# Node blocks of the MLP stage regrouped so each joins rows from both graph halves, with the piece schedule and x prefetch rebuilt around them

A Trainium2 kernel in Tile, reviewed for correctness before it was run.

## The reference

~~~python
import numpy as np
import jax
import jax.numpy as jnp
def _softmax(x, axis=-1):
    return jax.nn.softmax(x, axis=axis)
def _gelu(x):
    return jax.nn.gelu(x, approximate=True)
def _silu(x):
    return jax.nn.silu(x)
def _sigmoid(x):
    return jax.nn.sigmoid(x)
def _layernorm(x, axis=-1, eps=1e-05):
    m = jnp.mean(x, axis=axis, keepdims=True)
    v = jnp.var(x, axis=axis, keepdims=True)
    return (x - m) / jnp.sqrt(v + eps)
def _scatter_add(tgt, idx, src, axis=0):
    return tgt.at[idx].add(src)
def _segment_sum(src, seg, n):
    return jax.ops.segment_sum(src, seg, n)
kernel_name = 'mk_gnn_preln_d1_gnn_r8_08bc4e'
def setup_inputs(seed: int=0):
    np.random.seed(seed)
    _w = jnp.asarray
    def _rec_inputs():
        import jax
        import jax.numpy as jnp
        _gk = jax.random.key(seed)
        x = -0.0003713 + 1 * jax.random.normal(jax.random.fold_in(_gk, 1), (12500, 128), jnp.float32)
        _s = jax.random.randint(jax.random.fold_in(_gk, 2), (200000,), 0, 12500, jnp.int32)
        _d = jax.random.randint(jax.random.fold_in(_gk, 3), (200000,), 0, 12500, jnp.int32)
        _loop = jnp.arange(12500, dtype=jnp.int32)
        src = jnp.concatenate([_s, _d, _loop])
        dst = jnp.concatenate([_d, _s, _loop])
        _o = jnp.argsort(dst, stable=True)
        src = src[_o]
        dst = dst[_o]
        edge_attr_48 = -4.21973e-05 + 0.999841 * jax.random.normal(jax.random.fold_in(_gk, 12), (412500, 48), jnp.float32)
        return (x, src, dst, edge_attr_48)
    x, src, dst, edge_attr_48 = _rec_inputs()
    def _L0_gnn_setup():
        import jax, jax.numpy as jnp
        import numpy as np
        N_NODES = 12500
        N_EDGES = 200000
        NODE_DIM = 128
        EDGE_DIM = 48
        GLOBAL_DIM = 64
        N_GRAPHS = 64
        HIDDEN = 256
        key = jax.random.key(seed)
        ks = jax.random.split(key, 9)
        nodes = jax.random.normal(ks[0], (N_NODES, NODE_DIM), dtype=jnp.float32)
        edges = jax.random.normal(ks[1], (N_EDGES, EDGE_DIM), dtype=jnp.float32)
        edge_index = jax.random.randint(ks[2], (2, N_EDGES), 0, N_NODES, dtype=jnp.int64)
        batch = jnp.sort(jax.random.randint(ks[3], (N_NODES,), 0, N_GRAPHS, dtype=jnp.int64))
        graph_globals = jax.random.normal(ks[4], (N_GRAPHS, GLOBAL_DIM), dtype=jnp.float32)
        in_dim = NODE_DIM + EDGE_DIM + GLOBAL_DIM
        s1 = 1.0 / np.sqrt(in_dim)
        s2 = 1.0 / np.sqrt(HIDDEN)
        W1 = jax.random.uniform(ks[5], (in_dim, HIDDEN), minval=-s1, maxval=s1, dtype=jnp.float32)
        b1 = jax.random.uniform(ks[6], (HIDDEN,), minval=-s1, maxval=s1, dtype=jnp.float32)
        W2 = jax.random.uniform(ks[7], (HIDDEN, NODE_DIM), minval=-s2, maxval=s2, dtype=jnp.float32)
        b2 = jax.random.uniform(ks[8], (NODE_DIM,), minval=-s2, maxval=s2, dtype=jnp.float32)
        return {'nodes': nodes, 'edges': edges, 'edge_index': edge_index, 'batch': batch, 'graph_globals': graph_globals, 'W1': W1, 'b1': b1, 'W2': W2, 'b2': b2}
    _L0_gnn_all = _L0_gnn_setup()
    _L0_gnn_in = {k: v for k, v in _L0_gnn_all.items() if k in ('graph_globals', 'W1', 'b1', 'W2', 'b2')}
    del _L0_gnn_all
    return {'x': x, 'src': src, 'dst': dst, 'edge_attr_48': edge_attr_48, 'L0_gnn_graph_globals': _L0_gnn_in['graph_globals'], 'L0_gnn_W1': _L0_gnn_in['W1'], 'L0_gnn_b1': _L0_gnn_in['b1'], 'L0_gnn_W2': _L0_gnn_in['W2'], 'L0_gnn_b2': _L0_gnn_in['b2']}
def reference(x, src, dst, edge_attr_48, L0_gnn_graph_globals, L0_gnn_W1, L0_gnn_b1, L0_gnn_W2, L0_gnn_b2):
    import jax
    import jax.numpy as jnp
    def _L0_gnn_ref(nodes, edges, edge_index, batch, graph_globals, W1, b1, W2, b2):
        import jax, jax.numpy as jnp
        import numpy as np
        N_NODES = 12500
        N_EDGES = 200000
        NODE_DIM = 128
        EDGE_DIM = 48
        GLOBAL_DIM = 64
        N_GRAPHS = 64
        HIDDEN = 256
        recv = edge_index[1]
        agg = jax.ops.segment_sum(edges, recv, num_segments=N_NODES)
        u = graph_globals[batch]
        x = jnp.concatenate([nodes, agg, u], axis=1)
        h = jax.nn.relu(x @ W1 + b1)
        return h @ W2 + b2
    edge_index = jnp.stack([src, dst])
    batch0 = jnp.zeros((12500,), jnp.int32)
    h = jnp.maximum(_layernorm(x, axis=-1), 0.0)
    x = x + _L0_gnn_ref(h, edge_attr_48, edge_index, batch0, L0_gnn_graph_globals, L0_gnn_W1, L0_gnn_b1, L0_gnn_W2, L0_gnn_b2)
    return x
_drawn_inputs = setup_inputs
def setup_inputs(seed=0):
    import zlib
    import numpy as np
    out = dict(_drawn_inputs(seed))
    spreads = {}
    factors = {'L0_gnn_b1': 4.149}
    for name, (base, spread) in spreads.items():
        noise = np.random.default_rng([zlib.crc32(name.encode()), seed]).standard_normal(out[name].shape)
        drawn = base * np.exp(spread * noise) if base else spread * noise
        out[name] = jnp.asarray(drawn.astype(out[name].dtype))
    for name, factor in factors.items():
        out[name] = (out[name] * factor).astype(out[name].dtype)
    return out
~~~

## The kernel before

This version passed the check below.

~~~python
from contextlib import ExitStack
import concourse.bass as bass
import concourse.tile as tile
from concourse import mybir
from concourse.bass import ds
from concourse.masks import make_identity
from concourse._compat import with_exitstack
F32 = mybir.dt.float32
I32 = mybir.dt.int32
AF = mybir.ActivationFunctionType
OP = mybir.AluOpType
AX = mybir.AxisListType
DVE = mybir.EngineType.DVE
P = 128
EPS = 1e-5
@with_exitstack
def kernel_body(
    ctx: ExitStack,
    tc: tile.TileContext,
    x: bass.AP,
    dst: bass.AP,
    edge_attr: bass.AP,
    graph_globals: bass.AP,
    W1: bass.AP,
    b1: bass.AP,
    W2: bass.AP,
    b2: bass.AP,
    out: bass.AP,
):
    nc = tc.nc
    N, D = x.shape
    E, DE = edge_attr.shape
    G = graph_globals.shape[1]
    H = W1.shape[1]
    T = 8
    CE = P * T
    CG = 6
    GE = CG * CE
    SLIM, WIDE = 37, 44
    OFF = [-100, -69, 1 - SLIM, 0, 25, 57]
    WID = [WIDE, WIDE, SLIM, SLIM, WIDE, WIDE]
    PAD = -OFF[0]
    WG = OFF[-1] - OFF[0] + WID[-1]
    WA = 64
    HI = 64
    K2 = HI + DE
    NCH = -(-E // CE)
    NFULL = E // CE
    TAIL = E - NFULL * CE
    C0 = [0, NCH // 2, NCH]
    NI = -(-(C0[2] - C0[1]) // CG)
    NG = 2 * NI
    begins = [0, 2] + list(range(8, NI, 9)) + [NI]
    NB = len(begins) - 1
    IB = max(b - a for a, b in zip(begins, begins[1:]))
    assert -(-C0[1] // CG) == NI
    GB = P // CG * CG
    NH = H // P
    R = 4
    BN = R * P
    XBUFS = 4
    CL = 2
    PF = 15
    GSTEP = N * GE / E
    LEAST = int(GSTEP / 2) - 40
    sizes = [R] * (N // BN // 2 - 1) + [2, 2]
    NP = len(sizes)
    MID = sum(sizes) * P
    NM = N - 2 * MID
    END = MID + NM
    assert NM % R == 0 and NM < BN
    blocks = []
    for k, r in enumerate(sizes):
        a = sum(sizes[:k]) * P
        blocks += [(a, P, r), (END + a, P, r)]
    blocks.append((MID, NM // R, R))
    pairs = [[2 * k, 2 * k + 1] for k in range(NP)] + [[2 * NP]]
    shift = [PAD, -MID]
    LOW = [0, MID - OFF[0]]
    chunks = [min(CG, C0[s + 1] - C0[s] - i * CG) for s in range(2) for i in range(NI)]
    HIGH = [END - OFF[n - 1] - WID[n - 1] for n in chunks[:NI]] + [N - 1] * NI
    assert LOW[1] + OFF[0] + shift[1] == 0
    NC = max(max(h - LOW[g // NI] for g, h in enumerate(HIGH)) + WG, END + PAD + WA)
    BEGIN = [N * C0[s] * CE / E for s in range(2)]
    ready = [min(NI - 1, max(
        int(-(-(blocks[j][0] + blocks[j][2] * P + PAD + 1 - LEAST - BEGIN[s]) // GSTEP)) - 1
        for s, j in enumerate(pairs[k]))) for k in range(NP)]
    ctx.enter_context(tc.manual_schedule())
    const = ctx.enter_context(tc.tile_pool(name="const", bufs=1))
    big = ctx.enter_context(tc.tile_pool(name="big", bufs=1))
    psum = ctx.enter_context(tc.tile_pool(name="ps_agg", bufs=1, space=bass.MemoryType.PSUM))
    pst = ctx.enter_context(tc.tile_pool(name="ps_t", bufs=1, space=bass.MemoryType.PSUM))
    psh = ctx.enter_context(tc.tile_pool(name="ps_h", bufs=3, space=bass.MemoryType.PSUM))
    pso = ctx.enter_context(tc.tile_pool(name="ps_o", bufs=2, space=bass.MemoryType.PSUM))
    dp = ctx.enter_context(tc.tile_pool(name="dst", bufs=1))
    xp = ctx.enter_context(tc.tile_pool(name="x", bufs=XBUFS))
    sp = ctx.enter_context(tc.tile_pool(name="stats", bufs=1))
    mp = ctx.enter_context(tc.tile_pool(name="mlp", bufs=2))
    edge_ctx = ExitStack()
    ep = edge_ctx.enter_context(tc.tile_pool(name="edges", bufs=PF))
    ohp = edge_ctx.enter_context(tc.tile_pool(name="oh", bufs=2))
    aggT = big.tile([P, NC], F32)
    brow = const.tile([1, NB, 2 * IB * CG], F32)
    lo_i = const.tile([1, NG], I32)
    lo_f = const.tile([1, NG], F32)
    far_lo = const.tile([1, NG], F32)
    span = const.tile([P, NB, 2], F32)
    base = const.tile([P, NB, 2], F32)
    bad = const.tile([1, 1], I32)
    def load_edges(e, c0, n):
        f = min(n, NFULL - c0)
        if f:
            nc.sync.dma_start(
                e[:, :f], edge_attr[c0 * CE:(c0 + f) * CE].rearrange("(c p t) d -> p c (t d)", p=P, t=T))
        if f < n:
            last = TAIL // T
            nc.gpsimd.memset(e[:, f], 0.0)
            nc.sync.dma_start(
                e[:last, f], edge_attr[NFULL * CE:NFULL * CE + last * T].rearrange("(p t) d -> p (t d)", t=T))
            if TAIL % T:
                nc.sync.dma_start(
                    e[last:last + 1, f, :(TAIL % T) * DE],
                    edge_attr[None, NFULL * CE + last * T:E].rearrange("a t d -> a (t d)"))
    edges, hots, rels = {}, {}, {}
    e_loads = sorted(
        (c - C0[s], s, c, min(1 if s and c == C0[1] else CL, C0[s + 1] - c))
        for s in range(2) for c in C0[1:1 + s] + list(range(C0[s] + s, C0[s + 1], CL)))
    def next_edges():
        if e_loads:
            _, s, c, n = e_loads.pop(0)
            e = ep.tile([P, CL, T * DE], F32, name="e")
            load_edges(e, c, n)
            for k in range(n):
                edges[c + k] = (e[:, k], k == n - 1)
    def load_chunks(di, at, c, n, queue):
        full = max(0, min(n, NFULL - c))
        queue.dma_start(di[at:at + full], dst[c * CE:(c + full) * CE].rearrange("(c e) -> c e", e=CE))
        if full < n:
            for q in range(0, CE, TAIL):
                m = min(TAIL, CE - q)
                queue.dma_start(di[at + full:at + n, q:q + m], dst[None, E - m:E])
    def rows_of_block(b):
        return [sum(chunks[s * NI + begins[b]:s * NI + begins[b + 1]]) for s in range(2)]
    rows_in = [sum(rows_of_block(b)) for b in range(NB)]
    def load_dst(b, queue):
        di = dp.tile([P, CE], I32, name="di", bufs=2)
        at = 0
        for s, n in enumerate(rows_of_block(b)):
            load_chunks(di, at, C0[s] + begins[b] * CG, n, queue)
            at += n
        return di
    def rows_of(ap, a, m, r):
        return ap[a:a + m * r].rearrange("(p r) d -> p (r d)", p=m)
    xs, xts, xns, xbs, hTs, hids, pos = {}, {}, {}, {}, {}, {}, {}
    x_loads = []
    def load_x(k):
        if k >= len(pairs):
            return
        xt = xp.tile([P, 2, R * D], F32, name="xt")
        xts[k] = xt
        def load(i, j):
            a, m, r = blocks[j]
            f = m - m % 16
            nc.gpsimd.dma_start(xt[:f, i, :r * D], rows_of(x, a, f, r))
            if f < m:
                nc.gpsimd.dma_start(xt[f:m, i, :r * D], rows_of(x, a + f * r, m - f, r))
        for i, j in enumerate(pairs[k]):
            xs[j] = xt[:, i].rearrange("p (r d) -> p r d", d=D)
            x_loads.append((k, lambda i=i, j=j: load(i, j), step))
    came = {}
    def next_x(late=0):
        if x_loads and x_loads[0][2] <= step - late:
            k, load, _ = x_loads.pop(0)
            load()
            came[k] = step
    first = const.tile([1, NG], I32)
    first0 = const.tile([1, 2, begins[1]], I32)
    w1h = const.tile([D, H], F32)
    w1a = const.tile([P, H], F32)
    w1u = const.tile([G, H], F32)
    w2 = const.tile([P, NH, D], F32)
    b1_sb = const.tile([P, NH], F32)
    u = const.tile([G, 1], F32)
    b2_sb = const.tile([P, D], F32)
    bias = const.tile([P, NH], F32)
    with nc.allow_non_contiguous_dma(reason="a few hundred numbers, once"):
        begin = begins[1]
        nc.sync.dma_start(
            first0, dst[:2 * C0[1] * CE].rearrange("(a s e) -> a s e", a=1, s=2)[:, :, GE // 2:begin * GE:GE])
    dis = {0: load_dst(0, nc.scalar)}
    for i in range(PF):
        next_edges()
        if i == 1:
            dis[1] = load_dst(1, nc.sync)
    zero = const.tile([P, 1], F32)
    nc.gpsimd.memset(zero, 0.0)
    eps = const.tile([P, 1], F32)
    nc.gpsimd.memset(eps, EPS)
    offs = const.tile([1, CG], F32)
    cols = const.tile([1, 2 * IB, CG], F32)
    for k in range(CG):
        nc.gpsimd.memset(offs[:, k:k + 1], float(-OFF[k]))
        nc.gpsimd.memset(cols[:, :, k:k + 1], float(1 - WID[k]))
    cols = cols.rearrange("a i k -> a (i k)")
    one = const.tile([1, 1], F32)
    nc.gpsimd.memset(one, 1.0)
    ident = const.tile([P, P], F32)
    make_identity(nc, ident)
    iota = const.tile([P, WIDE], F32)
    nc.gpsimd.iota(iota, pattern=[[1, WIDE]], base=0, channel_multiplier=0,
                   allow_small_or_imprecise_dtypes=True)
    with nc.allow_non_contiguous_dma(reason="a few hundred numbers, once"):
        for s in range(2):
            mid0 = C0[s] * CE
            n = min(NI, (E - mid0) // GE)
            nc.gpsimd.dma_start(
                first[:, s * NI:s * NI + n],
                dst[mid0:mid0 + n * GE].rearrange("(a g e) -> a g e", a=1, e=GE)[:, :, GE // 2])
            for i in range(n, NI):
                m = mid0 + i * GE + GE // 2
                assert m < E
                nc.gpsimd.dma_start(first[:, s * NI + i:s * NI + i + 1], dst[None, m:m + 1])
    low = const.tile([1, NG], F32)
    high = const.tile([1, NG], F32)
    for s in range(2):
        nc.gpsimd.memset(low[:, s * NI:(s + 1) * NI], float(LOW[s]))
        nc.gpsimd.memset(high[:, s * NI:(s + 1) * NI], float(HIGH[s * NI]))
        if HIGH[(s + 1) * NI - 1] != HIGH[s * NI]:
            nc.gpsimd.memset(high[:, (s + 1) * NI - 1:(s + 1) * NI], float(HIGH[(s + 1) * NI - 1]))
    last_cols = const.tile([1, 2 * IB * CG], F32)
    at = 0
    for n in rows_of_block(NB - 1):
        nc.gpsimd.tensor_copy(last_cols[:, at:at + n], cols[:, :n])
        at += n
    for c in range(0, 2048, 1024):
        nc.gpsimd.memset(aggT[:, c:c + 1024], 0.0)
    step = -4
    for k in range(XBUFS):
        load_x(k)
    next_x()
    next_x()
    nc.gpsimd.memset(w1a, 0.0)
    with nc.allow_non_contiguous_dma(reason="a few hundred numbers, once"):
        nc.gpsimd.dma_start(w1h, W1[0:D])
        nc.gpsimd.dma_start(w1u, W1[D + DE:D + DE + G])
        nc.gpsimd.dma_start(u, graph_globals[0:1].rearrange("a g -> g a"))
        nc.gpsimd.dma_start(b1_sb, b1.rearrange("(a p) -> p a", p=P))
        nc.gpsimd.dma_start(w1a[0:DE], W1[D:D + DE])
        nc.gpsimd.dma_start(w1a[HI:K2], W1[D:D + DE])
        nc.gpsimd.dma_start(w2, W2.rearrange("(a p) d -> p a d", p=P))
        nc.gpsimd.dma_start(b2_sb, b2[None, :].to_broadcast([P, D]))
    for c in range(2048, NC, 1024):
        nc.gpsimd.memset(aggT[:, c:min(c + 1024, NC)], 0.0)
    least = const.tile([1, NG], F32)
    nc.gpsimd.iota(least, pattern=[[0, 2], [1, NI]], base=0, channel_multiplier=0,
                   allow_small_or_imprecise_dtypes=True)
    nc.gpsimd.memset(span, 0.0)
    warm = const.tile([P, 1], F32)
    nc.scalar.activation(warm, eps, AF.Sqrt, bias=eps)
    acc = []
    for i in range(2):
        ps = psum.tile([P, 512], F32, name=f"ps{i}")
        nc.vector.memset(ps, 0.0)
        acc.append(ps)
    spare = pso.tile([P, R, D], F32, name="po")
    def stir(n):
        for _ in range(n):
            nc.tensor.matmul(spare[:, 0], ident, ident, start=True, stop=True)
    Q = 4 * T
    def hot(i, s, k, t):
        c = ((k % 2) * 2 + s) * T + t
        if k // 2 == 1:
            return hots[i][:, c * SLIM:(c + 1) * SLIM]
        at = Q * SLIM + (k // 4 * Q + c) * WIDE
        return hots[i][:, at:at + WIDE]
    def onehot(i, pairs_of, half=None):
        if i >= NI:
            return
        if i not in hots:
            hots[i] = ohp.tile([P, Q * (SLIM + 2 * WIDE)], F32, name="oh")
        b = max(b for b in range(NB) if begins[b] <= i)
        r = rels[b][:, i - begins[b]]
        pairs_of = [h for h in pairs_of if 2 * h < max(chunks[i], chunks[NI + i])]
        if not pairs_of:
            return
        n = len(pairs_of)
        w = SLIM if pairs_of[0] == 1 else WIDE
        at = 0 if pairs_of[0] == 1 else Q * (SLIM + pairs_of[0] // 2 * WIDE)
        q = slice(0, Q) if half is None else slice(half * Q // 2, (half + 1) * Q // 2)
        m = q.stop - q.start
        nc.vector.tensor_tensor(
            hots[i][:, at:at + n * Q * w].rearrange("p (h q w) -> p h q w", h=n, w=w)[:, :, q],
            iota[:, None, None, :w].to_broadcast([P, n, m, w]),
            r[:, pairs_of[0]:pairs_of[-1] + 1:2, q][:, :, :, None].to_broadcast([P, n, m, w]), OP.is_equal)
    def contract(i, k):
        ps = acc[i % len(acc)]
        o = OFF[k] - OFF[0]
        groups = [(s, s * NI + i, C0[s] + i * CG + k) for s in range(2) if k < chunks[s * NI + i]]
        for t in range(T):
            for s, g, c in groups:
                nc.tensor.matmul(
                    ps[s * HI:s * HI + DE, o:o + WID[k]], edges[c][0][:, t * DE:(t + 1) * DE],
                    hot(i, s, k, t), start=(k == 0 and t == 0),
                    stop=(k == chunks[g] - 1 and t == T - 1), skip_group_check=True)
        for s, g, c in groups:
            if edges.pop(c)[1]:
                next_edges()
    def add(s, i):
        g = s * NI + i
        wg = OFF[chunks[g] - 1] - OFF[0] + WID[chunks[g] - 1]
        _, at = nc.values_load_multi_w_load_instructions(
            lo_i[0:1, g:g + 1], engines=[DVE], min_val=0, max_val=HIGH[g] - LOW[s],
            skip_runtime_bounds_check_because="clamped on the chip")
        h = slice(s * HI, s * HI + DE)
        to = aggT[h, ds(at[0], wg)]
        nc.vector.tensor_tensor(to, to, acc[i % len(acc)][h, :wg], OP.add)
    def first_nodes(b):
        at = 0
        for s, n in enumerate(rows_of_block(b)):
            g = s * NI + begins[b]
            m = -(-n // CG)
            nc.vector.tensor_tensor(
                brow[:, b, at:at + m * CG].rearrange("a (i k) -> a i k", k=CG),
                offs[:, None, :].to_broadcast([1, m, CG]),
                (first[:, g:g + m] if b else first0[:, s])[:, :, None].to_broadcast([1, m, CG]), OP.subtract)
            at += n
    def first_columns():
        nc.vector.tensor_tensor(lo_f, first, low, OP.max)
        nc.vector.tensor_tensor(lo_f, lo_f, high, OP.min)
        nc.vector.tensor_tensor(lo_i, lo_f, low, OP.subtract)
        nc.vector.tensor_tensor(far_lo, first, lo_f, OP.subtract)
        nc.vector.tensor_tensor(far_lo, far_lo, far_lo, OP.mult)
    def shift_dst(b, di):
        rows = rows_in[b]
        ra, rb = rows_of_block(b)
        pb = pst.tile([P, 2], F32, name="pt")
        nc.tensor.matmul(pb[:rows, 0:1], brow[:, b, :rows], one, start=True, stop=True)
        nc.tensor.matmul(pb[:rows, 1:2], (cols if b < NB - 1 else last_cols)[:, :rows], one, start=True, stop=True)
        nc.scalar.copy(base[:rows, b], pb[:rows])
        df = dp.tile([P, CE], F32, name="df", bufs=2)
        nc.scalar.activation(df[:rows], di[:rows], AF.Identity, bias=base[:rows, b, 0:1])
        return df
    def spread(b, df, parts=(0, 1), start=False):
        ra, rb = rows_of_block(b)
        if 0 in parts:
            rels[b] = dp.tile([P, IB, CG // 2, 4 * T], F32, name="rel", bufs=2)
            if b == NB - 1:
                nc.gpsimd.memset(rels[b][:, NI - 1 - begins[b]], 0.0)
        rv = rels[b].rearrange("p i h (k s t) -> p s t (i h k)", s=2, t=T)
        q = T // 2
        for t0 in [a * q for a in parts]:
            own = start and t0
            pt = turn_dst(df, ra + rb, t0, *((psh, "ph") if own else (pst, "pt")))
            nc.scalar.copy(rv[:, 0, t0:t0 + q, :ra], pt[:, :, :ra])
            (nc.vector.tensor_copy if start else nc.scalar.copy)(rv[:, 1, t0:t0 + q, :rb], pt[:, :, ra:ra + rb])
    def turn_dst(df, rows, t0, pool, name):
        dv = df.rearrange("c (p t) -> c t p", t=T)
        pt = pool.tile([P, T // 2, P], F32, name=name)
        for t in range(T // 2):
            nc.tensor.transpose(pt[:, t, :rows], dv[:rows, t0 + t, :], ident[:rows, :rows])
        return pt[:, :, :rows]
    def check_dst(b, df):
        rows = rows_in[b]
        for s, sign in ((0, -1.0), (1, 1.0)):
            far = dp.tile([P, CE], F32, name="far")
            nc.scalar.activation(far[:rows], df[:rows], AF.Relu, bias=(zero, base[:, b, 1:2])[s][:rows], scale=sign,
                                 accum_out=span[:rows, b, s:s + 1])
    def decide():
        wcol = const.tile([P, 1], F32)
        wrow = const.tile([1, P + 2 * NG], F32)
        wmax = const.tile([1, 1], F32)
        for s in range(2):
            h = least[:, s * NI:(s + 1) * NI]
            nc.vector.tensor_scalar(h, h, GSTEP, BEGIN[s] + LEAST, OP.mult, OP.add)
        nc.vector.tensor_tensor(wrow[:, P:P + NG], least, first, OP.subtract)
        nc.vector.tensor_copy(wrow[:, P + NG:], far_lo)
        nc.vector.tensor_reduce(wcol, span.rearrange("p b s -> p (b s)"), AX.X, OP.max)
        pw = pst.tile([1, P], F32, name="pt")
        nc.tensor.transpose(pw, wcol, ident)
        nc.vector.tensor_copy(wrow[:, :P], pw)
        nc.vector.tensor_reduce(wmax, wrow, AX.X, OP.max)
        nc.vector.tensor_scalar(bad, wmax, 0.0, 1.0, OP.max, OP.min)
    def first_bias():
        pb = pst.tile([P, NH], F32, name="pt")
        for a in range(NH):
            nc.tensor.matmul(pb[:, a:a + 1], w1u[:, a * P:(a + 1) * P], u, start=True, stop=True)
        nc.vector.tensor_tensor(bias, pb, b1_sb, OP.add)
    parts = []
    def normalization(k):
        js = pairs[k]
        _, m, nr = blocks[js[0]]
        q = len(js) * nr
        st = sp.tile([P, 2 * R, 6], F32, name="st", bufs=2)
        sc = sp.tile([P, 2 * R], F32, name="sc", bufs=2)
        sh = sp.tile([P, 2 * R], F32, name="sh", bufs=2)
        su = sp.tile([P, 2 * R], F32, name="su")
        def variance():
            me, qe, mo, qo = [st[:m, :q, i] for i in (1, 2, 4, 5)]
            di = sp.tile([P, 2 * R], F32, name="df2")
            va = sp.tile([P, 2 * R], F32, name="va")
            nc.vector.tensor_tensor(di[:m, :q], me, mo, OP.subtract)
            nc.vector.tensor_tensor(va[:m, :q], qe, qo, OP.add)
            nc.vector.tensor_tensor(su[:m, :q], me, mo, OP.add)
            nc.vector.tensor_tensor(di[:m, :q], di[:m, :q], di[:m, :q], OP.mult)
            nc.vector.scalar_tensor_tensor(va[:m, :q], di[:m, :q], D / 4.0, va[:m, :q], OP.mult, OP.add)
            nc.scalar.activation(sc[:m, :q], va[:m, :q], AF.Sqrt, bias=eps[:m], scale=1.0 / D)
        def finish():
            nc.vector.reciprocal(sc[:m, :q], sc[:m, :q])
            nc.vector.scalar_tensor_tensor(sh[:m, :q], su[:m, :q], -0.5, sc[:m, :q], OP.mult, OP.mult)
        def row(i, j, r):
            if r == 0:
                xns[j] = mp.tile([P, R, D], F32, name="xn")
            c = i * nr + r
            nc.scalar.activation(xns[j][:m, r], xs[j][:m, r], AF.Relu, bias=sh[:m, c:c + 1], scale=sc[:m, c:c + 1])
        for i, j in enumerate(js):
            for r in range(nr):
                parts.append((k, None, lambda i=i, j=j, r=r: nc.vector.bn_stats(st[:m, i * nr + r, :], xs[j][:m, r, :])))
        parts.append((k, None, variance))
        parts.append((k, None, finish))
        for i, j in enumerate(js):
            for r in range(nr):
                parts.append((k, j, lambda i=i, j=j, r=r: row(i, j, r)))
    def transpose(j):
        _, m, nr = blocks[j]
        pt = pst.tile([P, R, P], F32, name="pt")
        xn = xns.pop(j)
        for r in range(nr):
            nc.tensor.transpose(pt[:, r, :m], xn[:m, r], ident[:m, :m])
        hT = mp.tile([P, BN], F32, name="hT", bufs=4)
        hTs[j] = hT[:, :m * nr]
        nc.scalar.copy(hTs[j].rearrange("d (p r) -> d p r", r=nr), pt[:, :nr, :m].rearrange("d r p -> d p r"))
    phs = {}
    def hidden_x(k, a, j):
        _, m, nr = blocks[j]
        if a == 0:
            hids[j] = mp.tile([P, NH, R, P], F32, name="hid", bufs=4)
            js = pairs[k]
            if j == js[0]:
                n = len(js)
                xb = mp.tile([P, 2, R, D], F32, name="xb", bufs=2)
                nc.vector.tensor_tensor(xb[:m, :n, :nr], xts[k].rearrange("p i (r d) -> p i r d", d=D)[:m, :n, :nr],
                                        b2_sb[:m, None, None, :].to_broadcast([m, n, nr, D]), OP.add)
                for n, q in enumerate(js):
                    xbs[q] = xb[:, n]
        phs[j, a] = psh.tile([P, BN], F32, name="ph")
        for c in (0, HI):
            nc.tensor.matmul(phs[j, a][c:c + HI, :nr * m], w1h[:, a * P + c:a * P + c + HI], hTs[j],
                             start=True, stop=False, skip_group_check=True)
    def hidden_sums(k, a):
        js = pairs[k]
        if len(js) == 2:
            for s, j in enumerate(js):
                at = blocks[j][0] + shift[s]
                n = blocks[j][2] * P
                h = slice(s * HI, s * HI + DE)
                for c in (0, HI):
                    nc.tensor.matmul(phs[j, a][c:c + HI, :n], w1a[h, a * P + c:a * P + c + HI], aggT[h, at:at + n],
                                     start=False, stop=True, skip_group_check=True)
        else:
            for c in (0, HI):
                nc.tensor.matmul(phs[js[0], a][c:c + HI, :NM], w1a[:K2, a * P + c:a * P + c + HI], mid[:K2],
                                 start=False, stop=True, skip_group_check=True)
        for j in js:
            _, m, nr = blocks[j]
            nc.scalar.activation(hids[j][:, a, :nr, :m], phs.pop((j, a))[:, :nr * m].rearrange("h (p r) -> h r p", r=nr),
                                 AF.Relu, bias=bias[:, a:a + 1])
    def output(j, r):
        _, m, nr = blocks[j]
        if r == 0:
            pos[j] = pso.tile([P, R, D], F32, name="po")
        for a in range(NH):
            for c in range(0, m, HI):
                k = min(m, c + HI)
                nc.tensor.matmul(pos[j][c:k, r], hids[j][:, a, r, c:k], w2[:, a], start=(a == 0), stop=(a == NH - 1),
                                 skip_group_check=True)
        if r == nr - 1:
            late.append(j)
    def store(j):
        a0, m, nr = blocks[j]
        ot = mp.tile([P, R, D], F32, name="ot")
        nc.vector.tensor_tensor(ot[:m, :nr], pos.pop(j)[:m, :nr], xbs.pop(j)[:m, :nr], OP.add)
        k = m - m % 16
        od = ot[:, :nr].rearrange("p r d -> p (r d)")
        nc.sync.dma_start(rows_of(out, a0, k, nr), od[:k])
        if k < m:
            nc.sync.dma_start(rows_of(out, a0 + k * nr, m - k, nr), od[k:m])
    mid = big.tile([P, NM], F32)
    def copy_middle(s):
        at = MID + shift[s]
        h = slice(s * HI, s * HI + DE if s else HI)
        nc.scalar.copy(mid[h], aggT[h, at:at + NM])
    order = [j for js in pairs for j in js]
    early = [(at, 0.9, lambda j=j: turn(j)) for at, j in zip((11, 13, 20, 22), order)]
    pieces = early[:2]
    for k, js in enumerate(pairs):
        at = CG * ((ready + [NI - 1])[k] + 1) + 2
        nxt = pairs[k + 2] if k + 2 < len(pairs) else []
        if len(js) == 1:
            pieces.append((at, 0.0, lambda: copy_middle(0)))
        us = 0.9 * blocks[js[0]][2] / R
        parts_of = [(at - (8 if k else 12), us, lambda k=k, a=a, j=j: hidden_x(k, a, j)) for a in range(NH) for j in js]
        sums = [(at, us, lambda k=k, a=a: hidden_sums(k, a)) for a in range(NH)]
        m = len(js)
        pieces += parts_of[:m + 1] + (early[2:] if k == 0 else []) + sums[:1] + parts_of[m + 1:] + sums[1:]
        for s in range(2):
            if s < len(nxt):
                pieces.append((at, 0.9 * blocks[nxt[s]][2] / R, lambda j=nxt[s]: turn(j)))
            if s < len(js):
                for r in range(blocks[js[s]][2]):
                    pieces.append((at, 0.45, lambda j=js[s], r=r: output(j, r)))
    late = []
    begun = 0
    turned = -1
    freed = 0
    def next_part(force=False):
        nonlocal begun
        if not parts and begun < len(pairs) and (force or (
                begun in came and not any(q == begun for q, _, _ in x_loads) and came[begun] <= step - 8)):
            while x_loads and x_loads[0][0] <= begun:
                next_x()
            normalization(begun)
            begun += 1
        if parts and (force or parts[0][1] is None or turned >= pairs[max(parts[0][0] - 1, 0)][-1]
                      or parts[0][0] == 0):
            parts.pop(0)[2]()
    def normalized(j):
        return begun > j // 2 and all(q is None or q > j for _, q, _ in parts) and not (
            parts and parts[0][0] <= j // 2 and parts[0][1] is None)
    def turn(j):
        nonlocal turned
        while not normalized(j):
            next_part(True)
        transpose(j)
        turned = j
    def pop_piece():
        nonlocal freed
        pieces.pop(0)[2]()
        if freed < len(pairs) and xbs and max(xbs) >= pairs[freed][-1]:
            load_x(freed + XBUFS)
            freed += 1
    def store_late():
        while late:
            store(late.pop(0))
    stir(4)
    first_nodes(0)
    dfs = {0: shift_dst(0, dis[0])}
    stir(5)
    spread(0, dfs[0], start=True)
    stir(3)
    for h in range(3):
        for half in range(2):
            onehot(0, (h,), half)
    first_nodes(1)
    plan = {}
    def at_step(i, k, f):
        plan.setdefault(CG * i + k, []).append(f)
    def do_shift(b):
        dfs[b] = shift_dst(b, dis[b])
    def do_load(b):
        dis[b] = load_dst(b, nc.sync)
    for b in range(1, NB):
        i = begins[b]
        if b > 1:
            at_step(max(begins[b - 1], i - 7), 4, lambda b=b: do_load(b))
        at_step(max(0, i - 3), 2, lambda b=b: do_shift(b))
        at_step(max(0, i - 2), 4, lambda b=b: spread(b, dfs[b], (0,)))
        at_step(i - 1, 0, lambda b=b: spread(b, dfs[b], (1,)))
    for b in range(NB):
        at_step(begins[b] + (3 if b else 1), 5, lambda b=b: check_dst(b, dfs[b]))
    at_step(0, 3, first_columns)
    at_step(0, 5, lambda: [first_nodes(b) for b in range(2, NB)])
    at_step(1, 3, first_bias)
    at_step(2, 0, lambda: nc.gpsimd.memset(mid, 0.0))
    at_step(NI - 6, 0, lambda: copy_middle(1))
    at_step(NI - 1, 3, decide)
    credit = 0.0
    for step in range(CG * NI + 3):
        i, k = divmod(step, CG)
        if i < NI:
            contract(i, k)
        for f in plan.get(step, []):
            f()
        if step % 3 == 2:
            next_x(1)
        if k == 0:
            if i > 0:
                add(0, i - 1)
                add(1, i - 1)
        if k == 0:
            hots.pop(i - 1, None)
            onehot(i + 1, (0, 2))
        if k == 2:
            onehot(i + 1, (1,))
        store_late()
        for _ in range(2 if step % 2 or step < 20 else 1):
            next_part()
        credit = min(credit + 0.72, 1.2)
        n = len(pieces)
        while pieces and pieces[0][0] <= step and pieces[0][1] <= credit:
            credit -= pieces[0][1]
            pop_piece()
        if n == len(pieces) and step < 26:
            stir(1)
    while pieces:
        pop_piece()
        store_late()
    edge_ctx.close()
    isbad = nc.values_load(bad[0:1, 0:1], min_val=0, max_val=1,
                           skip_runtime_bounds_check_because="clamped to 0..1 on the chip")
    with tc.If(isbad >= 1):
        with tc.tile_pool(name="any", bufs=1) as ap:
            lo_row = ap.tile([1, P], I32, name="lo_row")
            hi_row = ap.tile([1, P], I32, name="hi_row")
            iota_a = ap.tile([P, WA], F32, name="iota_a")
            nc.gpsimd.iota(iota_a, pattern=[[1, WA]], base=0, channel_multiplier=0,
                           allow_small_or_imprecise_dtypes=True)
            nc.gpsimd.memset(aggT, 0.0)
            def windows(s, e_view, r_view, c):
                low_s, high_s = (0, END - 1) if s == 0 else (END, N - 1)
                lo, hi = [nc.values_load(row[0:1, c], min_val=low_s, max_val=high_s,
                                         skip_runtime_bounds_check_because="clamped on the chip")
                          for row in (lo_row, hi_row)]
                r = ap.tile([P, T], F32, name="r")
                nc.vector.tensor_scalar(r, r_view, float(WA), None, OP.add)
                with tc.For_i(lo, hi + 1, WA) as at:
                    at = nc.s_assert_within(at, low_s, high_s, skip_runtime_bounds_check_because="at most hi")
                    nc.vector.tensor_scalar(r, r, float(-WA), None, OP.add)
                    oh = ap.tile([P, T, WA], F32, name="oh2")
                    nc.vector.tensor_tensor(oh, iota_a[:, None, :].to_broadcast([P, T, WA]),
                                            r[:, :, None].to_broadcast([P, T, WA]), OP.is_equal)
                    h = slice(s * HI, s * HI + DE)
                    ps = acc[0][h, :WA]
                    for t in range(T):
                        nc.tensor.matmul(ps, e_view[:, t * DE:(t + 1) * DE], oh[:, t, :],
                                         start=(t == 0), stop=(t == T - 1))
                    to = aggT[h, ds(at + shift[s], WA)]
                    nc.vector.tensor_tensor(to, to, ps, OP.add)
            for s, (low_s, high_s) in enumerate(((0, END - 1), (END, N - 1))):
                for c0 in range(0, NCH, GB):
                    rows = min(GB, NCH - c0)
                    di = dp.tile([P, CE], I32, name="di", bufs=2)
                    load_chunks(di, 0, c0, rows, nc.sync)
                    df = dp.tile([P, CE], F32, name="df", bufs=2)
                    nc.vector.tensor_copy(df[:rows], di[:rows])
                    ends = ap.tile([P, 2], F32, name="ends")
                    nc.vector.tensor_reduce(ends[:rows, 0:1], df[:rows], AX.X, OP.min)
                    nc.vector.tensor_reduce(ends[:rows, 1:2], df[:rows], AX.X, OP.max)
                    nc.vector.tensor_scalar(ends[:rows], ends[:rows], float(low_s), float(high_s), OP.max, OP.min)
                    nc.vector.tensor_scalar(df[:rows], df[:rows], ends[:rows, 0:1], None, OP.subtract)
                    for q, row in ((0, lo_row), (1, hi_row)):
                        pr = pst.tile([1, P], F32, name="pt")
                        nc.tensor.transpose(pr[:, :rows], ends[:rows, q:q + 1], ident[:rows, :rows])
                        nc.vector.tensor_copy(row[:, :rows], pr[:, :rows])
                    rel = ap.tile([P, P, T], F32, name="rel")
                    for t0 in (0, T // 2):
                        nc.scalar.copy(rel[:, :rows, t0:t0 + T // 2].rearrange("p c t -> p t c"),
                                       turn_dst(df, rows, t0, pst, "pt"))
                    full = min(rows, NFULL - c0)
                    with tc.For_i(0, full, 1) as c:
                        e = ap.tile([P, T * DE], F32, name="e2")
                        nc.sync.dma_start(
                            e, edge_attr[ds(c * CE + c0 * CE, CE)].rearrange("(p t) d -> p (t d)", t=T))
                        windows(s, e, rel[:, ds(c, 1), :].rearrange("p c t -> p (c t)"), ds(c, 1))
                    if full < rows:
                        e = ap.tile([P, 1, T * DE], F32, name="e3")
                        load_edges(e, NFULL, 1)
                        windows(s, e[:, 0], rel[:, full, :], slice(full, full + 1))
        for s in range(2):
            copy_middle(s)
        for k, js in enumerate(pairs):
            load_x(k)
            while x_loads:
                next_x()
            normalization(k)
            while parts:
                parts.pop(0)[2]()
            for j in js:
                transpose(j)
            for a in range(NH):
                for j in js:
                    hidden_x(k, a, j)
                hidden_sums(k, a)
            for j in js:
                for r in range(blocks[j][2]):
                    output(j, r)
                store_late()
_INS = ["x", "dst", "edge_attr_48", "L0_gnn_graph_globals", "L0_gnn_W1", "L0_gnn_b1", "L0_gnn_W2", "L0_gnn_b2"]
_OUTS = [((12500, 128), "float32")]
def kernel(**inputs):
    import numpy as _np
    import concourse.bacc as _bacc
    import concourse.tile as _tile
    from concourse import mybir as _mybir
    from concourse.bass_utils import run_bass_kernel_spmd as _run
    nc = _bacc.Bacc("TRN2", target_bir_lowering=False, num_devices=1)
    arrays, args = {}, []
    for name in _INS:
        a = _np.ascontiguousarray(inputs[name])
        arrays[f"in_{name}_dram"] = a
        args.append(nc.dram_tensor(f"in_{name}_dram", a.shape, _mybir.dt.from_np(a.dtype), kind="ExternalInput").ap())
    for i, (shape, dtype) in enumerate(_OUTS):
        dt = _mybir.dt.from_np(_np.dtype(dtype))
        args.append(nc.dram_tensor(f"out_{i}_dram", shape, dt, kind="ExternalOutput").ap())
    with _tile.TileContext(nc) as tc:
        kernel_body(tc, *args)
    r = _run(nc, [arrays], core_ids=[0])
    got = tuple(r.results[0][f"out_{i}_dram"] for i in range(len(_OUTS)))
    return got[0]
~~~

## The change

Each full MLP block now holds 64 partitions of nodes from the low half and 64 from the high half. One block can therefore start as soon as both edge streams have passed it, instead of two blocks waiting as a pair. The aggregate matmuls of a block are crossed over its two hidden halves, so the two row groups of the array write different PSUM banks. Statistics are still computed on pairs of blocks, while transposes, hidden matmuls and outputs go block by block in a steady order. The x loads are paced by step number, and a slot is handed on only once its blocks have been transposed.

~~~diff
--- before.py
+++ after.py
@@ -58,34 +58,33 @@
     NH = H // P
     R = 4
     BN = R * P
     XBUFS = 4
+    PH = P // 2
     CL = 2
     PF = 15
     GSTEP = N * GE / E
     LEAST = int(GSTEP / 2) - 40
-    sizes = [R] * (N // BN // 2 - 1) + [2, 2]
-    NP = len(sizes)
-    MID = sum(sizes) * P
+    sizes = [2] + [R] * (N // BN - 1) + [2]
+    NB2 = len(sizes)
+    MID = sum(sizes) * PH
     NM = N - 2 * MID
     END = MID + NM
     assert NM % R == 0 and NM < BN
-    blocks = []
-    for k, r in enumerate(sizes):
-        a = sum(sizes[:k]) * P
-        blocks += [(a, P, r), (END + a, P, r)]
-    blocks.append((MID, NM // R, R))
-    pairs = [[2 * k, 2 * k + 1] for k in range(NP)] + [[2 * NP]]
+    blocks = [(sum(sizes[:j]) * PH, P, r) for j, r in enumerate(sizes)] + [(MID, NM // R, R)]
+    pairs = [[0]] + [list(range(j, min(j + 2, NB2 - 1))) for j in range(1, NB2 - 1, 2)] + [[NB2 - 1], [NB2]]
+    assert sorted(sum(pairs, [])) == list(range(NB2 + 1))
+    pair_of = {j: k for k, js in enumerate(pairs) for j in js}
     shift = [PAD, -MID]
     LOW = [0, MID - OFF[0]]
     chunks = [min(CG, C0[s + 1] - C0[s] - i * CG) for s in range(2) for i in range(NI)]
     HIGH = [END - OFF[n - 1] - WID[n - 1] for n in chunks[:NI]] + [N - 1] * NI
     assert LOW[1] + OFF[0] + shift[1] == 0
     NC = max(max(h - LOW[g // NI] for g, h in enumerate(HIGH)) + WG, END + PAD + WA)
     BEGIN = [N * C0[s] * CE / E for s in range(2)]
     ready = [min(NI - 1, max(
-        int(-(-(blocks[j][0] + blocks[j][2] * P + PAD + 1 - LEAST - BEGIN[s]) // GSTEP)) - 1
-        for s, j in enumerate(pairs[k]))) for k in range(NP)]
+        int(-(-(s * END + blocks[j][0] + blocks[j][2] * PH + PAD + 1 - LEAST - BEGIN[s]) // GSTEP)) - 1
+        for s in range(2))) for j in range(NB2)] + [NI - 1]
     ctx.enter_context(tc.manual_schedule())
     const = ctx.enter_context(tc.tile_pool(name="const", bufs=1))
     big = ctx.enter_context(tc.tile_pool(name="big", bufs=1))
     psum = ctx.enter_context(tc.tile_pool(name="ps_agg", bufs=1, space=bass.MemoryType.PSUM))
@@ -159,15 +158,19 @@
         xt = xp.tile([P, 2, R * D], F32, name="xt")
         xts[k] = xt
         def load(i, j):
             a, m, r = blocks[j]
+            if j < NB2:
+                for s in range(2):
+                    nc.gpsimd.dma_start(xt[s * PH:(s + 1) * PH, i, :r * D], rows_of(x, s * END + a, PH, r))
+                return
             f = m - m % 16
             nc.gpsimd.dma_start(xt[:f, i, :r * D], rows_of(x, a, f, r))
             if f < m:
                 nc.gpsimd.dma_start(xt[f:m, i, :r * D], rows_of(x, a + f * r, m - f, r))
         for i, j in enumerate(pairs[k]):
             xs[j] = xt[:, i].rearrange("p (r d) -> p r d", d=D)
-            x_loads.append((k, lambda i=i, j=j: load(i, j), step))
+            x_loads.append((k, lambda i=i, j=j: load(i, j), max(step, 16 * (k - 2) + 6)))
     came = {}
     def next_x(late=0):
         if x_loads and x_loads[0][2] <= step - late:
             k, load, _ = x_loads.pop(0)
@@ -237,19 +240,20 @@
     step = -4
     for k in range(XBUFS):
         load_x(k)
     next_x()
-    next_x()
     nc.gpsimd.memset(w1a, 0.0)
     with nc.allow_non_contiguous_dma(reason="a few hundred numbers, once"):
         nc.gpsimd.dma_start(w1h, W1[0:D])
+        next_x()
         nc.gpsimd.dma_start(w1u, W1[D + DE:D + DE + G])
         nc.gpsimd.dma_start(u, graph_globals[0:1].rearrange("a g -> g a"))
         nc.gpsimd.dma_start(b1_sb, b1.rearrange("(a p) -> p a", p=P))
         nc.gpsimd.dma_start(w1a[0:DE], W1[D:D + DE])
         nc.gpsimd.dma_start(w1a[HI:K2], W1[D:D + DE])
         nc.gpsimd.dma_start(w2, W2.rearrange("(a p) d -> p a d", p=P))
         nc.gpsimd.dma_start(b2_sb, b2[None, :].to_broadcast([P, D]))
+    next_x()
     for c in range(2048, NC, 1024):
         nc.gpsimd.memset(aggT[:, c:min(c + 1024, NC)], 0.0)
     least = const.tile([1, NG], F32)
     nc.gpsimd.iota(least, pattern=[[0, 2], [1, NI]], base=0, channel_multiplier=0,
@@ -429,12 +433,13 @@
         hT = mp.tile([P, BN], F32, name="hT", bufs=4)
         hTs[j] = hT[:, :m * nr]
         nc.scalar.copy(hTs[j].rearrange("d (p r) -> d p r", r=nr), pt[:, :nr, :m].rearrange("d r p -> d p r"))
     phs = {}
-    def hidden_x(k, a, j):
+    def hidden_x(j, a):
         _, m, nr = blocks[j]
         if a == 0:
             hids[j] = mp.tile([P, NH, R, P], F32, name="hid", bufs=4)
+            k = pair_of[j]
             js = pairs[k]
             if j == js[0]:
                 n = len(js)
                 xb = mp.tile([P, 2, R, D], F32, name="xb", bufs=2)
@@ -445,25 +450,26 @@
         phs[j, a] = psh.tile([P, BN], F32, name="ph")
         for c in (0, HI):
             nc.tensor.matmul(phs[j, a][c:c + HI, :nr * m], w1h[:, a * P + c:a * P + c + HI], hTs[j],
                              start=True, stop=False, skip_group_check=True)
-    def hidden_sums(k, a):
-        js = pairs[k]
-        if len(js) == 2:
-            for s, j in enumerate(js):
-                at = blocks[j][0] + shift[s]
-                n = blocks[j][2] * P
+    def hidden_sums(j, q):
+        at, m, nr = blocks[j]
+        n = nr * PH
+        if j < NB2:
+            for s in range(2):
+                a = s ^ q
                 h = slice(s * HI, s * HI + DE)
+                f = s * END + at + shift[s]
                 for c in (0, HI):
-                    nc.tensor.matmul(phs[j, a][c:c + HI, :n], w1a[h, a * P + c:a * P + c + HI], aggT[h, at:at + n],
-                                     start=False, stop=True, skip_group_check=True)
+                    nc.tensor.matmul(phs[j, a][c:c + HI, s * n:(s + 1) * n], w1a[h, a * P + c:a * P + c + HI],
+                                     aggT[h, f:f + n], start=False, stop=True, skip_group_check=True)
         else:
             for c in (0, HI):
-                nc.tensor.matmul(phs[js[0], a][c:c + HI, :NM], w1a[:K2, a * P + c:a * P + c + HI], mid[:K2],
+                nc.tensor.matmul(phs[j, q][c:c + HI, :NM], w1a[:K2, q * P + c:q * P + c + HI], mid[:K2],
                                  start=False, stop=True, skip_group_check=True)
-        for j in js:
-            _, m, nr = blocks[j]
-            nc.scalar.activation(hids[j][:, a, :nr, :m], phs.pop((j, a))[:, :nr * m].rearrange("h (p r) -> h r p", r=nr),
+        for a, h, f in ((q, 0, PH), (1 - q, PH, P)) if j < NB2 else ((q, 0, m),):
+            nc.scalar.activation(hids[j][:, a, :nr, h:f],
+                                 phs[j, a][:, h * nr:f * nr].rearrange("h (p r) -> h r p", r=nr),
                                  AF.Relu, bias=bias[:, a:a + 1])
     def output(j, r):
         _, m, nr = blocks[j]
         if r == 0:
@@ -480,35 +486,40 @@
         ot = mp.tile([P, R, D], F32, name="ot")
         nc.vector.tensor_tensor(ot[:m, :nr], pos.pop(j)[:m, :nr], xbs.pop(j)[:m, :nr], OP.add)
         k = m - m % 16
         od = ot[:, :nr].rearrange("p r d -> p (r d)")
+        if j < NB2:
+            for s in range(2):
+                nc.sync.dma_start(rows_of(out, s * END + a0, PH, nr), od[s * PH:(s + 1) * PH])
+            return
         nc.sync.dma_start(rows_of(out, a0, k, nr), od[:k])
         if k < m:
-            nc.sync.dma_start(rows_of(out, a0 + k * nr, m - k, nr), od[k:m])
+            nc.scalar.dma_start(rows_of(out, a0 + k * nr, m - k, nr), od[k:m])
     mid = big.tile([P, NM], F32)
     def copy_middle(s):
         at = MID + shift[s]
         h = slice(s * HI, s * HI + DE if s else HI)
         nc.scalar.copy(mid[h], aggT[h, at:at + NM])
-    order = [j for js in pairs for j in js]
-    early = [(at, 0.9, lambda j=j: turn(j)) for at, j in zip((11, 13, 20, 22), order)]
-    pieces = early[:2]
-    for k, js in enumerate(pairs):
-        at = CG * ((ready + [NI - 1])[k] + 1) + 2
-        nxt = pairs[k + 2] if k + 2 < len(pairs) else []
-        if len(js) == 1:
-            pieces.append((at, 0.0, lambda: copy_middle(0)))
-        us = 0.9 * blocks[js[0]][2] / R
-        parts_of = [(at - (8 if k else 12), us, lambda k=k, a=a, j=j: hidden_x(k, a, j)) for a in range(NH) for j in js]
-        sums = [(at, us, lambda k=k, a=a: hidden_sums(k, a)) for a in range(NH)]
-        m = len(js)
-        pieces += parts_of[:m + 1] + (early[2:] if k == 0 else []) + sums[:1] + parts_of[m + 1:] + sums[1:]
-        for s in range(2):
-            if s < len(nxt):
-                pieces.append((at, 0.9 * blocks[nxt[s]][2] / R, lambda j=nxt[s]: turn(j)))
-            if s < len(js):
-                for r in range(blocks[js[s]][2]):
-                    pieces.append((at, 0.45, lambda j=js[s], r=r: output(j, r)))
+    at = [CG * (g + 1) + 2 for g in ready]
+    size = [blocks[j][2] / R if j < NB2 else NM / BN for j in range(NB2 + 1)]
+    def piece_x(j, a):
+        pieces.append((at[j] - 8, 0.9 * size[j], lambda: hidden_x(j, a)))
+    pieces = [(8, 0.4, lambda: turn(0)), (12, 0.8, lambda: turn(1))]
+    piece_x(0, 0)
+    piece_x(0, 1)
+    for j in range(NB2 + 1):
+        if j == NB2:
+            pieces.append((at[j], 0.0, lambda: copy_middle(0)))
+        for q in range(2):
+            pieces.append((at[j], 0.6 * size[j], lambda j=j, q=q: hidden_sums(j, q)))
+        if j + 2 <= NB2:
+            pieces.append((at[j], 0.8 * size[j + 2], lambda j=j: turn(j + 2)))
+        if j < NB2:
+            piece_x(j + 1, 0)
+        for r in range(blocks[j][2]):
+            pieces.append((at[j], 0.45, lambda j=j, r=r: output(j, r)))
+        if j < NB2:
+            piece_x(j + 1, 1)
     late = []
     begun = 0
     turned = -1
     freed = 0
@@ -519,14 +530,13 @@
             while x_loads and x_loads[0][0] <= begun:
                 next_x()
             normalization(begun)
             begun += 1
-        if parts and (force or parts[0][1] is None or turned >= pairs[max(parts[0][0] - 1, 0)][-1]
-                      or parts[0][0] == 0):
+        if parts and (force or parts[0][1] is None or turned >= parts[0][1] - 2):
             parts.pop(0)[2]()
     def normalized(j):
-        return begun > j // 2 and all(q is None or q > j for _, q, _ in parts) and not (
-            parts and parts[0][0] <= j // 2 and parts[0][1] is None)
+        return begun > pair_of[j] and all(q is None or q > j for _, q, _ in parts) and not (
+            parts and parts[0][0] <= pair_of[j] and parts[0][1] is None)
     def turn(j):
         nonlocal turned
         while not normalized(j):
             next_part(True)
@@ -534,9 +544,9 @@
         turned = j
     def pop_piece():
         nonlocal freed
         pieces.pop(0)[2]()
-        if freed < len(pairs) and xbs and max(xbs) >= pairs[freed][-1]:
+        if freed < len(pairs) and xbs and max(xbs) >= pairs[freed][-1] and turned >= pairs[freed][-1]:
             load_x(freed + XBUFS)
             freed += 1
     def store_late():
         while late:
@@ -593,14 +603,14 @@
             onehot(i + 1, (1,))
         store_late()
         for _ in range(2 if step % 2 or step < 20 else 1):
             next_part()
-        credit = min(credit + 0.72, 1.2)
+        credit = min(credit + 0.75, 1.2)
         n = len(pieces)
         while pieces and pieces[0][0] <= step and pieces[0][1] <= credit:
             credit -= pieces[0][1]
             pop_piece()
-        if n == len(pieces) and step < 26:
+        if n == len(pieces) and step < 14:
             stir(1)
     while pieces:
         pop_piece()
         store_late()
@@ -675,13 +685,13 @@
             while parts:
                 parts.pop(0)[2]()
             for j in js:
                 transpose(j)
-            for a in range(NH):
-                for j in js:
-                    hidden_x(k, a, j)
-                hidden_sums(k, a)
             for j in js:
+                for a in range(NH):
+                    hidden_x(j, a)
+                for q in range(2):
+                    hidden_sums(j, q)
                 for r in range(blocks[j][2]):
                     output(j, r)
                 store_late()
 _INS = ["x", "dst", "edge_attr_48", "L0_gnn_graph_globals", "L0_gnn_W1", "L0_gnn_b1", "L0_gnn_W2", "L0_gnn_b2"]
~~~

## The check

The check is the build for the chip, then a run in the instruction-level simulator with its race detector on. The run must end, and the outputs must be finite and agree with the reference within bounds. The ways it can end:

A. it passes
B. a data race: two accesses to the same memory (SBUF, PSUM or DRAM) that nothing orders, a PSUM bank conflict among them
C. a semaphore race: a wait that different increments can meet, or an increment or clear that is not ordered with a wait and can change what the wait sees
D. deadlock or hang: instructions wait on each other for ever, whether the build finds the cycle, the simulator stops, or the run times out
E. NaN or inf turns up in an output or on the way
F. wrong values: finite, but they differ from the reference by more than the check allows
G. a read of memory that was never written or still holds another tile's data, or an access out of bounds
H. the build refuses the kernel: no space, an operand or instruction that the hardware rules do not allow, or a check of the builder such as low-precision accumulation
I. the chip stops the program with an error

## The review, before the run

**Geometry.** `sizes` is 2, then 23 fours, then 2, which sums to 96. So `MID` = 6144, `NM` = 212, `END` = 6356, as before. `NB2` = 25, and `pairs` has 15 entries: `[0]`, `[1,2]` … `[21,22]`, `[23]`, `[24]`, `[25]`. All blocks of one entry have the same row count. Loads and stores use `s * END + a`, which reaches 6356 + 6144 = 12500 exactly, so every row is covered once.

**Layout.** `hT` column `p*nr + r` with `p = s*64 + p'` is `s*n + offset`, where `n = nr * PH`. This matches `phs[j, a][c:c + HI, s * n:(s + 1) * n]` and `f = s * END + at + shift[s]`. The highest `f + n` is 6356, below `NC` = 6556. For q=0 the matmuls finish (s0,a0) and (s1,a1), and for q=1 the other two. The activation list `((q, 0, PH), (1 - q, PH, P))` reads exactly those quarters.

**Readiness.** The formula keeps its form per half. `at` comes to 14, 20, 32, 38, 50 … 194, 206, 206, 206. `add` of the ready group is emitted two steps earlier, and the next window starts above the block's end by `least`, which `decide` still checks.

**PSUM `ph` (least trusted).** ACT reads `ph[j,1]` columns n..2n after q=0. PE then writes columns 0..n of the same bank for q=1. The columns are disjoint, so only bank-level ordering keeps them apart. Tile serializes any same-bank pair within a tensor. The earlier version already relied on this when ACT and DVE read different columns of one `pt` in `spread(..., start=True)`. That wait also separates the two row tiles that write `ph[j,1]` in turn.

The matmul with `start=False` after an earlier `stop=True` in the bank is sound. As the Trainium skill's PSUM page states, `last_mm` has no effect and accumulation follows the written bits. `hidden_x` set those bits over all columns, and `skip_group_check=True` is given.

**Slots, in program order.**
- `ph` (3): two live; both are finished before `hidden_x(j+1,0)`.
- `xn` (2): a row of j needs `turned >= j - 2`, and a forced row has `turned` = j−1.
- `hT` (4): at most two live. `hid` (4): `sums` to `output`, one at a time.
- `xb` (2): entry k needs the stores of entry k−2, which are emitted earlier. The credit cap of 1.2 prevents catching up, and the tail calls `store_late()` after each piece.
- `po` (2): the last `stir` is at step 11 and the first `output` is at step 14 or later, so `spare` is free by then.
- `xt` (4): `load_x(freed + XBUFS)` waits for the `xb` read and for `turned`, so all readers are already emitted.
- Undeleted `phs` entries are harmless; `hTs` and `hids` were never popped either.

**Build-time loop.** `while x_loads and x_loads[0][0] <= begun: next_x()` would spin for ever if a load's time were still ahead. Times are 6, 22, 38, 54, 70 … 182, 198 for k = 2, 3, 4, 5, 6 … 13, 14. The earliest forced turns are at 20, 38, 56, 74, 86 … 194, 206, always later. In the fallback `step` is 206 and the largest time is max(206, 198), so `next_x` proceeds. `load_x(k)` is always called before `normalization(k)`, so there is no missing key.

**Middle block.** `copy_middle(0)` precedes `hidden_sums(25, ·)`. 53 rows by 4 gives 212 columns, split 48 + 5 for DMA. The tail DMA on the scalar queue is plain HWDGE.

**Names.** `NP`, `order` and `early` are no longer used. `at` as a list is shadowed locally wherever a function other than `piece_x` uses that name. Both callers of `hidden_x` and `hidden_sums` are updated.

**Numerics.** The products and sums are unchanged, in fp32.

Chances: A 86%, B 4%, C 1%, D 3%, E 0.5%, F 2.5%, G 1.5%, H 1.2%, I 0.3%.

Forecast: A.

## The result

The version passed the check.

## An earlier try

An earlier version of this change failed with a data race:

~~~text
PsumBankConflict: PSUM bank conflict (core 0): PE WRITE(ph_669) and the earlier PE WRITE(ph_669) both use PSUM bank 4, partitions 0-31, and nothing orders them: the earlier instruction is PE instruction #298 and engine PE is only synchronized with PE instructions through #238. PSUM collision: two Tensor Engine matmuls from different row tiles (stationary operands at SBUF partitions 64 and 0, tiling mode 64x64) write the same PSUM bank quadrant (partitions 0-63 and 0-63) without ordering. The PE array runs different row tiles of one tiling mode concurrently; on trn2 this is NRT error 1004 (PSUM_COLLISION) at 4 or more fp32 columns per matmul and silently wrong sums at 1-2 columns. Order the two with a semaphore wait, or put them on different banks. (neuron-cc's scheduler fences such pairs, in a pass concourse does not run; Tile serializes the accesses to each PSUM bank.)
Prior Instruction I-695 :  PE Matmult wait:S[DVE_49]>=58 out=[dt.float32@ph_669_set+128:[[512, 64], [1, 128]]] in=[dt.float32@aggT_93_set+419796:[[6556, 48], [1, 128]], dt.float32@w1a_104_set+16512:[[256, 48], [1, 64]]] start_tensor_calc=False stop_tensor_calc=True tile_size=(64, 64) tile_position=(64, 0) 
[cut]
~~~

From that version to this one:

~~~diff
--- before.py
+++ after.py
@@ -466,8 +466,9 @@
             for c in (0, HI):
                 nc.tensor.matmul(phs[j, q][c:c + HI, :NM], w1a[:K2, q * P + c:q * P + c + HI], mid[:K2],
                                  start=False, stop=True, skip_group_check=True)
-        for a in [[], [0, 1]][q] if j < NB2 else [q]:
-            nc.scalar.activation(hids[j][:, a, :nr, :m], phs.pop((j, a))[:, :nr * m].rearrange("h (p r) -> h r p", r=nr),
+        for a, h, f in ((q, 0, PH), (1 - q, PH, P)) if j < NB2 else ((q, 0, m),):
+            nc.scalar.activation(hids[j][:, a, :nr, h:f],
+                                 phs[j, a][:, h * nr:f * nr].rearrange("h (p r) -> h r p", r=nr),
                                  AF.Relu, bias=bias[:, a:a + 1])
     def output(j, r):
         _, m, nr = blocks[j]
~~~

## Why

**The two row tiles that write each `ph` bank.** This is the riskiest place, and the earlier try decides it. Within one call, `a = s ^ q` sends row tile 0 (s=0) and row tile 64 (s=1) to different `ph` tiles, each one bank of 512 fp32 columns. Over the two calls, each bank takes both row tiles:

- `phs[j, 0]` gets row tile 0 at q=0 and row tile 64 at q=1.
- `phs[j, 1]` gets row tile 64 at q=0 and row tile 0 at q=1.

What separates the two writes is the activation at the end of q=0, through `for a, h, f in ((q, 0, PH), (1 - q, PH, P))`. It reads both banks once their q=0 matmuls are done. Tile orders the q=1 matmuls behind that read because they use the same bank, although the columns differ. The chain is PE, then ACT, then PE, and each change of engine needs a wait.

The earlier try had `for a in [[], [0, 1]][q]`, so nothing read the banks between the calls. The earlier write in its message can be placed:

- The output starts at column 128 with 128 columns, so `n` is 128 and s=1.
- The weight offset 16512 is 64·256 + 128, so a=1 and c=0.
- The `aggT` offset 419796 is 64·6556 + 212, which is block 0.

That is block 0, q=0, s=1. The later write comes from partition 0, which fits q=1, s=0 into the same `phs[0, 1]`; its own text is cut. PE was "only synchronized with PE instructions through #238", so no wait stood between two writes of one engine. The shown difference between the versions is only the activation loop.

Two nearby slips, both not run. With `a = q` instead of `s ^ q`, both row tiles would write one bank back to back inside a single call. Keeping `phs.pop` would remove the entry at q=0 and fail its lookup at q=1 while the kernel is built.

**Columns read.** After q=0, bank 0 is complete in columns 0..n and bank 1 in n..2n; after q=1, the other two quarters. The activation reads exactly these. Swapping the two ranges would read sums without the aggregate term: wrong finite values, not run.

**Accumulation.** `hidden_x` writes every used column with `start=True`, and both calls add with `start=False`. An ACT read in between does not change the written bits, as the Trainium skill's "PSUM — Partial Sum Buffer" says.

**Node mapping.** Load and store use `s * END + a` with `PH` partitions per half; the sums read the same nodes as `nr * PH` columns from `s * END + at + shift[s]`. The ranges end at 6356 + 6144 = 12500.

**Paced x loads.** `while x_loads and x_loads[0][0] <= begun: next_x()` spins while the kernel is built if a load's time lies ahead. Loads for k = 2, 3, 4, 5 become due at steps 6, 22, 38, 54; the first forced turns come at 20, 38, 56, 74. The margin is thin at the end: with a slope of 17 the load for k = 14 would be due at step 210, after the last step, 206, and the loop would spin; not run.

**xt slots.** The new `turned >= pairs[freed][-1]` is already met by the list order, since `turn(j + 2)` precedes `piece_x(j + 1, 0)`. It serves as a guard.

**Not settled.** The output does not say whether the branch under `isbad >= 1` ran. The pass alone does not say which waits Tile emitted.

## On a chip

The tool message says an unordered pair of row tiles on one bank quadrant gives NRT error 1004 at 4 or more columns, or silently wrong sums at 1-2 columns; the pass shows the simulator found none in what it ran. No run on a chip is shown, so timing and collision behaviour there stay open.

## The review in hindsight

The forecast was right, and it picked the right place as least trusted. The deciding step was "That wait also separates the two row tiles that write `ph[j,1]` in turn", which names the ACT read as the thing between the two PE writes. The earlier try, identical except for the activation loop, confirms it.

There is one real weakness in the support. "Tile serializes any same-bank pair within a tensor" was taken as a general rule. Read literally, it would also have cleared the earlier try, where two PE writes to one bank had no wait between them. The rule helps here only because a different engine touches the bank in between. The review also named only `ph[j,1]`; `ph[j,0]` has the mirrored pair, row tile 0 and then row tile 64, closed by the same activation loop.

## What to carry to other kernels

When matmuls contract over different partition ranges, list for each PSUM bank which row tiles write it and in what order. Two writes from different row tiles of one tiling mode to the same PSUM bank quadrant need a wait or an explicit drain between them, and program order on PE, even under Tile, did not supply one in the earlier try. A read of that bank by another engine between them can supply it, if waits order the read after the first write and before the second, so postponing or merging such a read can remove an ordering that no line states.
